# Attention data movement through DRAM scratch in fewer, larger DMAs, half-step interleaving of the row-maxima matmuls, and batch 1's output projection moved into the FFN loop

A Trainium2 kernel in raw Bass, reviewed for correctness before it was run.

## The reference

~~~python
import numpy as np
import jax
import jax.numpy as jnp
def _softmax(x, axis=-1):
    return jax.nn.softmax(x, axis=axis)
def _gelu(x):
    return jax.nn.gelu(x, approximate=True)
def _silu(x):
    return jax.nn.silu(x)
def _sigmoid(x):
    return jax.nn.sigmoid(x)
def _layernorm(x, axis=-1, eps=1e-05):
    m = jnp.mean(x, axis=axis, keepdims=True)
    v = jnp.var(x, axis=axis, keepdims=True)
    return (x - m) / jnp.sqrt(v + eps)
def _scatter_add(tgt, idx, src, axis=0):
    return tgt.at[idx].add(src)
def _segment_sum(src, seg, n):
    return jax.ops.segment_sum(src, seg, n)
kernel_name = 'mk_seq_postln_d1_jaxref_r4_859797'
def setup_inputs(seed: int=0):
    np.random.seed(seed)
    _w = jnp.asarray
    def _L0_attn_setup():
        import jax, jax.numpy as jnp
        import numpy as np
        B, T, D = (2, 512, 512)
        HQ, HKV = (32, 8)
        HD = D // HQ
        G = HQ // HKV
        ROPE_BASE = 10000.0
        def _rope(q, k):
            t, d = (q.shape[2], q.shape[3])
            inv_freq = 1.0 / ROPE_BASE ** (jnp.arange(0, d, 2, dtype=jnp.float32) / d)
            ang = jnp.arange(t, dtype=jnp.float32)[:, None] * inv_freq[None, :]
            cos = jnp.concatenate([jnp.cos(ang), jnp.cos(ang)], axis=-1)[None, None]
            sin = jnp.concatenate([jnp.sin(ang), jnp.sin(ang)], axis=-1)[None, None]
            def rot_half(x):
                x1, x2 = jnp.split(x, 2, axis=-1)
                return jnp.concatenate([-x2, x1], axis=-1)
            return (q * cos + rot_half(q) * sin, k * cos + rot_half(k) * sin)
        key = jax.random.key(seed)
        ks = jax.random.split(key, 5)
        s = 0.02
        x = jax.random.normal(ks[0], (B, T, D), dtype=jnp.float32)
        Wq = jax.random.normal(ks[1], (D, D), dtype=jnp.float32) * s
        Wk = jax.random.normal(ks[2], (HKV * HD, D), dtype=jnp.float32) * s
        Wv = jax.random.normal(ks[3], (HKV * HD, D), dtype=jnp.float32) * s
        Wo = jax.random.normal(ks[4], (D, D), dtype=jnp.float32) * s
        return {'x': x, 'Wq': Wq, 'bq': jnp.zeros((D,), jnp.float32), 'Wk': Wk, 'bk': jnp.zeros((HKV * HD,), jnp.float32), 'Wv': Wv, 'bv': jnp.zeros((HKV * HD,), jnp.float32), 'Wo': Wo, 'bo': jnp.zeros((D,), jnp.float32)}
    _L0_attn_in = _L0_attn_setup()
    def _L0_ffn_setup():
        import jax, jax.numpy as jnp
        import numpy as np
        HIDDEN = 512
        INTER = 1408
        B, S = (2, 512)
        def _ternary(key, shape):
            return jax.random.randint(key, shape, -1, 2).astype(jnp.float32)
        key = jax.random.key(seed)
        ks = jax.random.split(key, 7)
        x = jax.random.normal(ks[0], (B, S, HIDDEN), dtype=jnp.float32)
        gate_w = _ternary(ks[1], (INTER, HIDDEN))
        up_w = _ternary(ks[2], (INTER, HIDDEN))
        down_w = _ternary(ks[3], (HIDDEN, INTER))
        gate_s = jax.random.uniform(ks[4], (INTER,), minval=0.01, maxval=0.1, dtype=jnp.float32)
        up_s = jax.random.uniform(ks[5], (INTER,), minval=0.01, maxval=0.1, dtype=jnp.float32)
        down_s = jax.random.uniform(ks[6], (HIDDEN,), minval=0.01, maxval=0.1, dtype=jnp.float32)
        return {'x': x, 'gate_w': gate_w, 'up_w': up_w, 'down_w': down_w, 'gate_s': gate_s, 'up_s': up_s, 'down_s': down_s}
    _L0_ffn_in = _L0_ffn_setup()
    _d = {'L0_attn_x': _L0_attn_in['x'], 'L0_attn_Wq': _L0_attn_in['Wq'], 'L0_attn_bq': _L0_attn_in['bq'], 'L0_attn_Wk': _L0_attn_in['Wk'], 'L0_attn_bk': _L0_attn_in['bk'], 'L0_attn_Wv': _L0_attn_in['Wv'], 'L0_attn_bv': _L0_attn_in['bv'], 'L0_attn_Wo': _L0_attn_in['Wo'], 'L0_attn_bo': _L0_attn_in['bo'], 'L0_ffn_gate_w': _L0_ffn_in['gate_w'], 'L0_ffn_up_w': _L0_ffn_in['up_w'], 'L0_ffn_down_w': _L0_ffn_in['down_w'], 'L0_ffn_gate_s': _L0_ffn_in['gate_s'], 'L0_ffn_up_s': _L0_ffn_in['up_s'], 'L0_ffn_down_s': _L0_ffn_in['down_s']}
    _x0 = _d['L0_attn_x']
    _d['L0_attn_x'] = jax.random.normal(jax.random.fold_in(jax.random.key(seed), 1), (2, 1024, 512), dtype=_x0.dtype)
    del _x0
    return _d
def reference(L0_attn_x, L0_attn_Wq, L0_attn_bq, L0_attn_Wk, L0_attn_bk, L0_attn_Wv, L0_attn_bv, L0_attn_Wo, L0_attn_bo, L0_ffn_gate_w, L0_ffn_up_w, L0_ffn_down_w, L0_ffn_gate_s, L0_ffn_up_s, L0_ffn_down_s):
    def _L0_attn_ref(x, Wq, bq, Wk, bk, Wv, bv, Wo, bo):
        import jax, jax.numpy as jnp
        import numpy as np
        B, T, D = (2, 512, 512)
        HQ, HKV = (32, 8)
        HD = D // HQ
        G = HQ // HKV
        ROPE_BASE = 10000.0
        def _rope(q, k):
            t, d = (q.shape[2], q.shape[3])
            inv_freq = 1.0 / ROPE_BASE ** (jnp.arange(0, d, 2, dtype=jnp.float32) / d)
            ang = jnp.arange(t, dtype=jnp.float32)[:, None] * inv_freq[None, :]
            cos = jnp.concatenate([jnp.cos(ang), jnp.cos(ang)], axis=-1)[None, None]
            sin = jnp.concatenate([jnp.sin(ang), jnp.sin(ang)], axis=-1)[None, None]
            def rot_half(x):
                x1, x2 = jnp.split(x, 2, axis=-1)
                return jnp.concatenate([-x2, x1], axis=-1)
            return (q * cos + rot_half(q) * sin, k * cos + rot_half(k) * sin)
        b, t, _ = x.shape
        Q = (x @ Wq.T + bq).reshape(b, t, HQ, HD).transpose(0, 2, 1, 3)
        K = (x @ Wk.T + bk).reshape(b, t, HKV, HD).transpose(0, 2, 1, 3)
        V = (x @ Wv.T + bv).reshape(b, t, HKV, HD).transpose(0, 2, 1, 3)
        Q, K = _rope(Q, K)
        K = jnp.repeat(K, G, axis=1)
        V = jnp.repeat(V, G, axis=1)
        scores = jnp.einsum('bhqd,bhkd->bhqk', Q, K) / np.sqrt(HD).astype(np.float32)
        w = jax.nn.softmax(scores, axis=-1)
        attn = jnp.einsum('bhqk,bhkd->bhqd', w, V)
        out = attn.transpose(0, 2, 1, 3).reshape(b, t, D)
        return out @ Wo.T + bo
    def _L0_ffn_ref(x, gate_w, up_w, down_w, gate_s, up_s, down_s):
        import jax, jax.numpy as jnp
        import numpy as np
        HIDDEN = 512
        INTER = 1408
        B, S = (2, 512)
        def _ternary(key, shape):
            return jax.random.randint(key, shape, -1, 2).astype(jnp.float32)
        b, s, h = x.shape
        xf = x.reshape(b * s, h)
        g = jnp.einsum('th,ih->ti', xf, gate_w) * gate_s
        u = jnp.einsum('th,ih->ti', xf, up_w) * up_s
        hdn = jax.nn.silu(g) * u
        out = jnp.einsum('ti,hi->th', hdn, down_w) * down_s
        return out.reshape(b, s, -1)
    x = L0_attn_x
    x = _layernorm(x + _L0_attn_ref(x, L0_attn_Wq, L0_attn_bq, L0_attn_Wk, L0_attn_bk, L0_attn_Wv, L0_attn_bv, L0_attn_Wo, L0_attn_bo), axis=-1)
    x = _layernorm(x + _L0_ffn_ref(x, L0_ffn_gate_w, L0_ffn_up_w, L0_ffn_down_w, L0_ffn_gate_s, L0_ffn_up_s, L0_ffn_down_s), axis=-1)
    return x
_drawn_inputs = setup_inputs
def setup_inputs(seed=0):
    import zlib
    import numpy as np
    out = dict(_drawn_inputs(seed))
    spreads = {'L0_attn_bq': (0.0, 0.8),
     'L0_attn_bk': (0.0, 0.8),
     'L0_attn_bv': (0.0, 0.1),
     'L0_attn_bo': (0.0, 0.1)}
    factors = {'L0_attn_Wq': 8.0, 'L0_attn_Wk': 8.0, 'L0_attn_Wv': 6.824}
    for name, (base, spread) in spreads.items():
        noise = np.random.default_rng([zlib.crc32(name.encode()), seed]).standard_normal(out[name].shape)
        drawn = base * np.exp(spread * noise) if base else spread * noise
        out[name] = jnp.asarray(drawn.astype(out[name].dtype))
    for name, factor in factors.items():
        out[name] = (out[name] * factor).astype(out[name].dtype)
    return out
~~~

## The kernel before

This version passed the check below.

~~~python
from contextlib import ExitStack
import numpy as np
import concourse.bass as bass
import concourse.mybir as mybir
F32 = mybir.dt.float32
BF16 = mybir.dt.bfloat16
ALU = mybir.AluOpType
ACT = mybir.ActivationFunctionType
AX = mybir.AxisListType
B, T, D = 2, 1024, 512
NKV, HD, F = 8, 16, 1408
KT = D // 128
FI = F // 128
NG = B * NKV
LEAD = 3
NP_ = 8
QPART = (0, 0, 0, 1, 1, 2)
KPART = (0, 1, 2, 0, 1, 0)
class Count:
    def __init__(self, sem):
        self.sem, self.v = sem, 0
    def add(self, n=1):
        self.v += n
        return (self, self.v)
    def now(self):
        return (self, self.v)
class Queue:
    def __init__(self):
        self.items, self.seen = [], {}
    def wait(self, *points):
        for c, v in points:
            if v > self.seen.get(c, 0):
                self.seen[c] = v
                self.items.append(lambda e, c=c, v=v: e.wait_ge(c.sem, v))
    def do(self, fn, c=None, n=1):
        if c is None:
            self.items.append(fn)
            return None
        self.items.append(lambda e: fn(e).then_inc(c.sem, n))
        return c.add(n)
    def run(self, e):
        for f in self.items:
            f(e)
def post_ln_layer(nc, xT_d, x_d, wqk_d, wv_d, bqk_d, bv_d, wo_d, bo_d, wg_d, wu_d, wd_d, gs_d, us_d, ds_d,
                  cos_d, sin_d, id_d, out_d):
    mscr = nc.dram_tensor("mscr", [2, 96, 128], BF16, kind="Internal").ap()
    dscr = nc.dram_tensor("dscr", [8, 8, 1024], F32, kind="Internal").ap()
    rscr = nc.dram_tensor("rscr", [8, 8, 1024], F32, kind="Internal").ap()
    with ExitStack() as ctx:
        def sb(name, shape, dt=F32):
            return ctx.enter_context(nc.sbuf_tensor(name, shape, dt))
        def count(name):
            return Count(ctx.enter_context(nc.semaphore(name)))
        wo = sb("wo", [128, KT, 512])
        x1a = sb("x1a", [128, 8, 512])
        bo = sb("bo", [128, 512])
        ds = sb("ds", [128, 512])
        bv = sb("bv", [128, 128])
        bqk = sb("bqk", [128, 5])
        gs = sb("gs", [128, FI])
        us = sb("us", [128, FI])
        ident = sb("ident", [128, 128])
        identb = sb("identb", [128, 128], BF16)
        half = sb("half", [128, 8])
        st = sb("st", [128, 2, 6])
        mv = sb("mv", [128, 2, 2])
        ve = sb("ve", [128, 2, 2])
        nmx = sb("nmx", [128, 2, 32])
        rmx = sb("rmx", [128, 2, 32])
        mp = sb("mp", [128, 2, 96], BF16)
        mrow = sb("mrow", [96, 2, 128], BF16)
        dn = sb("dn", [128, 64])
        rn = sb("rn", [128, 64])
        A = sb("A", [128, 17152])
        wqk = A[:, 0:2560].rearrange("p (m k c) -> p m k c", m=5, k=KT)
        wv = A[:, 2560:3072].rearrange("p (k c) -> p k c", k=KT)
        xT = A[:, 3072:7168].rearrange("p (h k t) -> p h k t", h=2, k=KT)
        cosT = A[:, 7168:8192]
        sinT = A[:, 8192:9216]
        qraw = [A[:, 9216 + 1024 * i:10240 + 1024 * i] for i in range(2)]
        qrot = A[:, 11264:12288]
        QTp = [A[:, 12288 + 1536 * i:13824 + 1536 * i].bitcast(BF16).rearrange("p (a t) -> p a t", a=3)
               for i in range(2)]
        KTp = A[:, 15360:16896].bitcast(BF16).rearrange("p (a t) -> p a t", a=3)
        wg = A[:, 0:5632].rearrange("p (i k c) -> p i k c", i=FI, k=KT)
        wu = A[:, 5632:11264].rearrange("p (i k c) -> p i k c", i=FI, k=KT)
        wd = A[:, 11264:16896].rearrange("p (i c) -> p i c", i=FI)
        NB_ = 7680 + 512 * NP_ + 2208 + 1024 + 6144 + 1024
        Bn = sb("Bn", [128, NB_])
        o = 0
        Qt, Kt = [], []
        for i in range(3):
            Qt.append(Bn[:, o:o + 2048].bitcast(BF16).rearrange("p (g t) -> p g t", g=4))
            Kt.append(Bn[:, o + 2048:o + 2560].bitcast(BF16))
            o += 2560
        Pb = [Bn[:, o + 512 * i:o + 512 * i + 512] for i in range(NP_)]
        o += 512 * NP_
        Vflat = Bn[:, o:o + 2208]
        Vp = Bn[:, o:o + 2176].rearrange("p (b t v c) -> p b t v c", b=B, t=8, v=NKV)
        vo = o
        o += 2208
        pvs = [Bn[:, o + 512 * i:o + 512 * i + 512] for i in range(2)]
        o += 1024
        AT = [Bn[:, o + 1024 * i:o + 1024 * i + 1024] for i in range(6)]
        o += 6144
        RB = Bn[:, o:o + 1024]
        o += 1024
        assert o == NB_
        x1T = Bn[:, 0:8192].rearrange("p (b k t) -> p b k t", b=4, k=KT)
        fo = 8192
        sg = [Bn[:, fo + 512 * i:fo + 512 * i + 512] for i in range(2)]
        hT = [Bn[:, fo + 1024 + 512 * i:fo + 1536 + 512 * i] for i in range(3)]
        zz = [Bn[:, fo + 2560 + 512 * i:fo + 3072 + 512 * i] for i in range(4)]
        x1b = sb("x1b", [128, 8, 512])
        PSA = ctx.enter_context(nc.psum_tensor("PSA", [128, 4, 512], F32))
        PS2 = ctx.enter_context(nc.psum_tensor("PS2", [128, 2, 512], F32))
        PV = ctx.enter_context(nc.psum_tensor("PV", [128, 2, 512], F32))
        sp, pe, act, dve, pool = (Queue() for _ in range(5))
        def load(dst, src, name, q=sp):
            c = count(name)
            return q.do(lambda e: e.dma_start(dst, src), c, 16)
        r_wqk = [None] * 5
        r_xT = [[None, None], [None, None]]
        r_wqk[4] = load(wqk[:, 4], wqk_d[:, 4], "l_wk")
        r_xT[0][0] = load(xT[:, 0], xT_d[0, 0], "l_xT0")
        r_xT[0][1] = load(xT[:, 1], xT_d[0, 1], "l_xT1")
        r_bqk = load(bqk[:, :], bqk_d, "l_bqk")
        r_cos = load(cosT, cos_d, "l_cos")
        r_sin = load(sinT, sin_d, "l_sin")
        r_wqk[0] = load(wqk[:, 0], wqk_d[:, 0], "l_wq0")
        r_wv = load(wv, wv_d, "l_wv")
        r_bv = load(bv[:, :], bv_d, "l_bv")
        r_id = load(ident[:, :], id_d, "l_id2")
        for m in (1, 2, 3):
            r_wqk[m] = load(wqk[:, m], wqk_d[:, m], f"l_wq{m}")
        r_wo = load(wo[:, :, :], wo_d, "l_wo")
        r_bo = load(bo[:, :], bo_d, "l_bo")
        r_ds = load(ds[:, :], ds_d, "l_ds")
        r_gs = load(gs[:, :], gs_d, "l_gs")
        r_us = load(us[:, :], us_d, "l_us")
        c_x = [count(f"l_x{b}") for b in range(B)]
        r_x = [sp.do(lambda e: e.dma_start(x1a[:, :, :], x_d[0]), c_x[0], 16),
               sp.do(lambda e: e.dma_start(x1b[:, :, :], x_d[1]), c_x[1], 16)]
        x1 = [x1a[:, :, :], x1b[:, :, :]]
        c_cst = count("c_cst")
        dve.do(lambda e: e.memset(Vflat, 1.0), c_cst)
        for i in range(3):
            dve.do(lambda e, i=i: e.memset(Kt[i][96:99, :], 1.0), c_cst)
        r_cst = dve.do(lambda e: e.memset(half[:, :], -0.5), c_cst)
        c_idb = count("c_idb")
        act.wait(r_id)
        r_idb = act.do(lambda e: e.copy(identb[:, :], ident[:, :]), c_idb)
        c_xb = count("c_xb")
        r_xb = []
        def add_bo(b):
            pool.wait(r_x[b], r_bo)
            for t in range(8):
                v = pool.do(lambda e, t=t: e.tensor_tensor(x1[b][:, t, :], x1[b][:, t, :], bo[:, :], ALU.add), c_xb)
            r_xb.append(v)
        c_fill = count("c_fill")
        c_rel = [count("c_rel0"), count("c_rel1")]
        ring = [0]
        def slot():
            s = ring[0] % 2
            ring[0] += 1
            pe.wait(c_rel[s].now())
            return s, PSA[:, 2 * s:2 * s + 2, :]
        c_ev = count("c_ev")
        c_rot = count("c_rot")
        c_rp = count("c_rp")
        c_hm = count("c_hm")
        c_lp = count("c_lp")
        c_rep = [count(f"c_rep{i}") for i in range(3)]
        c_v = count("c_v")
        qn = [0]
        free_raw = [(), ()]
        free_rot = [()]
        free_parts = {0: [], 1: [], "k": []}
        r_parts = {}
        last_xT = {}
        def project(b, m, fast):
            s, ps = slot()
            pe.wait(r_wqk[m])
            for h in range(2):
                pe.wait(r_xT[b][h])
                for k in range(KT):
                    last = h == 1 and k == KT - 1
                    r = pe.do(lambda e, h=h, k=k: e.matmul(ps[:, h, :], wqk[:, m, k, :], xT[:, h, k, :],
                                                           start=(k == 0), stop=(k == KT - 1)),
                              c_fill if last else None)
            last_xT[b] = r
            i = qn[0] % 2
            qn[0] += 1
            raw = qraw[i]
            act.wait(r, r_bqk, *free_raw[i])
            r_ev = act.do(lambda e: e.activation(raw.rearrange("p (a t) -> p a t", a=2), ps, ACT.Identity,
                                                 bias=bqk[:, m:m + 1]), c_rel[s])
            sp.wait(r_ev, *free_rot[0])
            sp.do(lambda e: e.dma_start(qrot[0:64, :], raw[64:128, :]), c_rot, 16)
            r_rot = sp.do(lambda e: e.dma_start(qrot[64:128, :], raw[0:64, :]), c_rot, 16)
            q = dve if fast else pool
            q.wait(r_ev, r_rot, r_cos, r_sin)
            q.do(lambda e: e.tensor_tensor(raw, raw, cosT, ALU.mult), c_rp)
            r = q.do(lambda e: e.tensor_tensor(qrot, qrot, sinT, ALU.mult), c_rp)
            q.wait(r)
            r = q.do(lambda e: e.tensor_tensor(raw, raw, qrot, ALU.add), c_rp)
            key = "k" if m == 4 else m % 2
            dst = KTp if m == 4 else QTp[m % 2]
            yield
            act.wait(r, *free_parts[key])
            free_parts[key] = []
            r = act.do(lambda e: e.copy(dst[:, 0, :], raw), c_hm)
            yield
            dve.wait(r)
            r = dve.do(lambda e: e.tensor_tensor(qrot, raw, dst[:, 0, :], ALU.subtract), c_lp)
            free_raw[i] = (r,)
            yield
            act.wait(r)
            r = act.do(lambda e: e.copy(dst[:, 1, :], qrot), c_hm)
            yield
            dve.wait(r)
            r = dve.do(lambda e: e.tensor_tensor(dst[:, 2, :], qrot, dst[:, 1, :], ALU.subtract), c_lp)
            free_rot[0] = (r,)
            r_parts[b, m] = r
        def values(b):
            s, ps = slot()
            pe.wait(r_wv)
            for t in range(8):
                pe.wait(r_xT[b][t // 4])
                for k in range(KT):
                    last = t == 7 and k == KT - 1
                    r = pe.do(lambda e, t=t, k=k: e.matmul(
                        ps[:, t // 4, 128 * (t % 4):128 * (t % 4) + 128],
                        xT[:, t // 4, k, 128 * (t % 4):128 * (t % 4) + 128], wv[:, k, :],
                        start=(k == 0), stop=(k == KT - 1)), c_fill if last else None)
            last_xT[b] = r
            dve.wait(r, r_bv, r_cst)
            for h in range(2):
                dve.do(lambda e, h=h: e.tensor_tensor(
                    Vp[:, b, 4 * h:4 * h + 4, :, 0:HD],
                    ps[:, h, :].rearrange("p (t v c) -> p t v c", t=4, v=NKV),
                    bv[:, :].rearrange("p (o v c) -> p o v c", o=1, v=NKV).to_broadcast([128, 4, NKV, HD]),
                    ALU.add), c_v if h == 0 else c_rel[s])
            return c_rel[s].now()
        c_mr = [count(f"c_mr{i}") for i in range(3)]
        r_s2last = {}
        r_rep = {}
        def gather(n):
            b, kv = divmod(n, NKV)
            i = n % 3
            if n >= 3:
                sp.wait(r_s2last[n - 3])
            sp.wait(r_parts[b, 4])
            for j in range(6):
                v = sp.do(lambda e, j=j: e.dma_start(Kt[i][16 * j:16 * j + 16, :], KTp[kv:128:8, KPART[j], :]),
                          c_rep[i], 16)
            sp.wait(r_parts[b, kv // 2])
            src = QTp[(kv // 2) % 2]
            for g in range(4):
                for j in range(6):
                    v = sp.do(lambda e, j=j, g=g: e.dma_start(Qt[i][16 * j:16 * j + 16, g, :],
                                                              src[4 * (kv % 2) + g:128:8, QPART[j], :]),
                              c_rep[i], 16)
            r_rep[n] = v
            free_parts["k"].append(v)
            free_parts[(kv // 2) % 2].append(v)
        c_mx = count("c_mx")
        c_ms = count("c_ms")
        c_mrow = count("c_mrow")
        c_md = [count(f"c_md{i}") for i in range(2)]
        r_mx = {}
        r_mp = {}
        r_mr = {}
        r_mread = [(), ()]
        def maxima(n, g, qt):
            i = n % 3
            s, ps = slot()
            pe.wait(r_rep[n])
            for h in range(2):
                r = pe.do(lambda e, h=h: e.matmul(ps[:, h, :], Qt[i][0:96, g, 128 * qt:128 * qt + 128],
                                                  Kt[i][0:96, 512 * h:512 * h + 512], start=True, stop=True),
                          c_fill if h == 1 else None)
            dve.wait(r)
            if (g, qt) == (0, 0) and n >= 2:
                dve.wait(r_mp[n - 2])
            r_mx[n] = dve.do(lambda e: e.tensor_reduce(nmx[:, n % 2, 8 * g + qt:8 * g + qt + 1], ps, AX.XY,
                                                       ALU.max, negate=True), c_rel[s])
            r_mxs[n, s] = r_mx[n]
        r_mxs = {}
        def split_max(n):
            a, r_, m = nmx[:, n % 2, :], rmx[:, n % 2, :], mp[:, n % 2, :].rearrange("p (g a t) -> p g a t", g=4, a=3)
            av, rv = a.rearrange("p (g t) -> p g t", g=4), r_.rearrange("p (g t) -> p g t", g=4)
            dve.wait(r_mxs[n, 0], r_mxs[n, 1])
            if n >= 2:
                dve.wait(r_trd[n - 2])
            for k in range(2):
                src = av if k == 0 else rv
                r = dve.do(lambda e, k=k, src=src: e.tensor_copy(m[:, :, k, :], src), c_ms)
                dve.wait(r)
                dst = rv if k == 0 else m[:, :, 2, :]
                r = dve.do(lambda e, k=k, src=src, dst=dst: e.tensor_tensor(dst, src, m[:, :, k, :], ALU.subtract),
                           c_ms)
                dve.wait(r)
            r_mp[n] = r
        r_trd = {}
        def turn_max(n):
            s, ps = slot()
            pe.wait(r_mp[n], r_idb)
            pb = ps[0:96, 0, 0:64].bitcast(BF16)
            r = pe.do(lambda e: e.transpose(pb, mp[:, n % 2, :], identb[:, :]), c_fill)
            r_trd[n] = r
            dve.wait(r)
            if n >= 2:
                dve.wait(r_mw[n - 2])
            r = dve.do(lambda e: e.tensor_copy(mrow[:, n % 2, :], pb), c_rel[s])
            sp.wait(r)
            if n >= 2:
                sp.wait(r_mr[n - 2])
            r = sp.do(lambda e: e.dma_start(mscr[n % 2], mrow[:, n % 2, :]), c_md[n % 2], 16)
            r_mw[n] = r
            sp.wait(r)
            i = n % 3
            r_mr[n] = sp.do(lambda e: e.dma_start(
                Qt[i][96:99, :, :], mscr[n % 2].rearrange("(g a t) c -> a g (t c)", g=4, a=3)), c_mr[i], 16)
        r_mw = {}
        c_s2 = count("c_s2")
        c_exp = count("c_exp")
        c_pv = count("c_pv")
        c_pve = count("c_pve")
        s2n = [0]
        r_exp = {}
        r_pv = {}
        r_vp = {}
        r_pve = {}
        c_num = [count(f"c_num{i}") for i in range(2)]
        c_dr = count("c_dr")
        c_rc = count("c_rc")
        c_rw = count("c_rw")
        c_rb = count("c_rb")
        c_at = count("c_at")
        r_at = {}
        r_num = {}
        r_pj = {}
        r_den = {}
        def scores(n, qh, kt, g):
            i = n % 3
            c = s2n[0]
            s2n[0] += 1
            if c >= 2:
                pe.wait(r_exp[c - 2])
            pe.wait(r_mr[n], r_rep[n])
            r = pe.do(lambda e: e.matmul(PS2[:, c % 2, :], Kt[i][0:99, 128 * kt:128 * kt + 128],
                                         Qt[i][0:99, g, 512 * qh:512 * qh + 512], start=True, stop=True), c_s2)
            r_s2last[n] = r
            act.wait(r)
            if c >= NP_:
                act.wait(r_pv[(c - NP_) // 4])
            r_exp[c] = act.do(lambda e: e.activation(Pb[c % NP_], PS2[:, c % 2, :], ACT.Exp, scale=0.25), c_exp)
        def weigh(u):
            n, w = divmod(u, 16)
            qh, kt = divmod(w, 8)
            b, kv = divmod(n, NKV)
            bank = (2 * n + qh) % 2
            if kt == 0:
                pe.wait(r_vp[b])
                if 2 * n + qh >= 2:
                    pe.wait(r_pve[2 * n + qh - 2])
            for g in range(4):
                c = 4 * u + g
                pe.wait(r_exp[c])
                r = pe.do(lambda e, g=g, c=c: e.matmul(
                    PV[32 * g:32 * g + 32, bank, :],
                    Bn[:, vo + ((b * 8 + kt) * NKV + kv) * 17:vo + ((b * 8 + kt) * NKV + kv) * 17 + 32],
                    Pb[c % NP_], start=(kt == 0), stop=(kt == 7), tile_position=(0, 32 * g)),
                    c_pv if g == 3 else None)
            r_pv[u] = r
            if kt == 7:
                finish(n, qh, r)
        def finish(n, qh, r):
            b, kv = divmod(n, NKV)
            h = 2 * n + qh
            kc = b * 4 + kv // 2
            at = AT[kc % 6]
            act.wait(r)
            if h >= 2:
                act.wait(*r_num[h - 2])
            r_pve[h] = act.do(lambda e: e.copy(pvs[h % 2], PV[:, h % 2, :]), c_pve)
            sp.wait(r_pve[h])
            if kc >= 6:
                sp.wait(r_pj[0])
            for g in range(4):
                v = sp.do(lambda e, g=g: e.dma_start(
                    at[64 * (kv % 2) + 16 * g:64 * (kv % 2) + 16 * g + 16, 512 * qh:512 * qh + 512],
                    pvs[h % 2][32 * g:32 * g + 16, :]), c_num[h % 2], 16)
            d = sp.do(lambda e: e.dma_start(dscr[kc, 4 * (kv % 2):4 * (kv % 2) + 4, 512 * qh:512 * qh + 512],
                                            pvs[h % 2][16:128:32, :]), c_num[h % 2], 16)
            r_num[h] = (d,)
            if kv % 2 == 1 and qh == 1:
                sp.wait(*r_num[h - 1], *r_num[h])
                if kc >= 1:
                    sp.wait(r_recip[kc - 1])
                r = sp.do(lambda e: e.dma_start(dn[:, :], dscr[kc].rearrange("h (a c) -> (h a) c", c=64)), c_dr, 16)
                dve_later.append((kc, r))
        r_recip = {}
        r_rw = {}
        dve_later = []
        def reciprocals():
            while dve_later:
                kc, r = dve_later.pop(0)
                dve.wait(r)
                if kc >= 1:
                    dve.wait(r_rw[kc - 1])
                r_recip[kc] = dve.do(lambda e: e.reciprocal(rn[:, :], dn[:, :]), c_rc)
                sp.wait(r_recip[kc])
                r = sp.do(lambda e: e.dma_start(rscr[kc].rearrange("h (a c) -> (h a) c", c=64), rn[:, :]), c_rw, 16)
                r_rw[kc] = r
                sp.wait(r)
                if kc >= 1:
                    sp.wait(r_at[kc - 1])
                for h in range(8):
                    r = sp.do(lambda e, h=h: e.dma_start(
                        RB[16 * h:16 * h + 16, :], rscr[kc, h:h + 1, :].to_broadcast([16, 1024])), c_rb, 16)
                at = AT[kc % 6]
                pool.wait(r, r_num[4 * kc][0], r_num[4 * kc + 1][0], r_num[4 * kc + 2][0], r_num[4 * kc + 3][0])
                r_at[kc] = pool.do(lambda e: e.tensor_tensor(at, at, RB, ALU.mult), c_at)
        c_y = count("c_y")
        c_st = count("c_st")
        c_ve = count("c_ve")
        c_x1 = count("c_x1")
        r_x1 = {}
        def normalise(dst, src, r_src, done, then):
            dve.wait(*r_src, *last_ln)
            for j in range(2):
                r = dve.do(lambda e, j=j: e.bn_stats(st[:, j, :], src[j]), c_st)
            dve.wait(r)
            for j in range(2):
                r = dve.do(lambda e, j=j: e.bn_aggr(mv[:, j, :], st[:, j, :]), c_st)
            pool.wait(r, r_cst)
            r = pool.do(lambda e: e.tensor_scalar(ve[:, 0, :], mv[:, :, 1], 1e-5, None, ALU.add), c_ve)
            pool.wait(r)
            r = pool.do(lambda e: e.tensor_tensor(ve[:, 1, :], ve[:, 0, :], half[:, 0:2], ALU.pow), c_ve)
            yield
            dve.wait(r)
            for j in range(2):
                r = dve.do(lambda e, j=j: e.tensor_scalar(dst[j], src[j], mv[:, j, 0:1], ve[:, 1, j:j + 1],
                                                          ALU.subtract, ALU.mult), done)
            last_ln[:] = [r]
            then(r)
        last_ln = []
        def out_project(b, t2):
            s, ps = slot()
            pe.wait(r_wo)
            for j in range(2):
                t = 2 * t2 + j
                for k in range(KT):
                    kc = 4 * b + k
                    pe.wait(r_at[kc])
                    r = pe.do(lambda e, j=j, k=k, t=t, kc=kc: e.matmul(
                        ps[:, j, :], AT[kc % 6][:, 128 * t:128 * t + 128], wo[:, k, :],
                        start=(k == 0), stop=(k == KT - 1)), c_fill if (j, k) == (1, KT - 1) else None)
            r_pj[b] = r
            y = x1[b][:, 2 * t2:2 * t2 + 2, :]
            dve.wait(r, r_xb[b])
            r = dve.do(lambda e: e.tensor_tensor(y, y, ps, ALU.add), c_rel[s])
            rows = [x1[b][:, 2 * t2 + j, :] for j in range(2)]
            yield from normalise(rows, rows, [r], c_x1, lambda r: r_x1.__setitem__((b, t2), r))
        def whole(*gens):
            for g in gens:
                for _ in g:
                    pass
        def spread(gen, n, w, step):
            def go():
                try:
                    next(gen)
                except StopIteration:
                    return
                at = cur[0] + step
                background.setdefault(divmod(at, 16), []).append(go)
            background.setdefault((n, w), []).append(go)
        cur = [0]
        whole(project(0, 4, True), project(0, 0, True))
        r_vp[0] = values(0)
        gather(0)
        gather(1)
        background = {}
        def put(n, w, f):
            background.setdefault((n, w), []).append(f)
        stream = []
        for n in range(NG):
            stream += [(n, g, qt) for g in range(4) for qt in range(8)]
        pos = [0]
        def advance(k):
            for _ in range(k):
                if pos[0] < len(stream):
                    n, g, qt = stream[pos[0]]
                    if g == 0 and qt == 0:
                        pass
                    maxima(n, g, qt)
                    pos[0] += 1
                    if (g, qt) == (3, 7):
                        split_max(n)
                        turns.append(n)
                    elif (g, qt) == (0, 1) and turns:
                        turn_max(turns.pop(0))
        turns = []
        for k in range(32):
            advance(1)
            if k == 12:
                whole(project(0, 1, True))
        advance(2)
        while turns:
            turn_max(turns.pop(0))
        advance(2 * LEAD - 2)
        add_bo(0)
        add_bo(1)
        for m in (2, 3):
            spread(project(0, m, False), 2 * m - 3, 4, 2)
        def load_b1():
            sp.wait(last_xT[0])
            for h in range(2):
                r_xT[1][h] = load(xT[:, h], xT_d[1, h], f"l_xTb{h}")
        put(4, 0, load_b1)
        spread(project(1, 4, False), 5, 4, 2)
        spread(project(1, 0, False), 5, 14, 2)
        put(6, 14, lambda: r_vp.__setitem__(1, values(1)))
        for m in (1, 2, 3):
            spread(project(1, m, False), 2 * m + 5, 4, 2)
        r_w = {}
        def load_ffn():
            sp.wait(last_xT[1], r_parts[1, 3], r_rep[NG - 1])
            for i in range(FI):
                for nm, dst, src in (("g", wg, wg_d), ("u", wu, wu_d), ("d", wd, wd_d)):
                    r_w[nm, i] = load(dst[:, i], src[:, i], f"l_w{nm}{i}")
        for t2 in range(4):
            spread(out_project(0, t2), 9, 1 + 4 * t2, 2)
        for n in range(NG):
            if n + 2 < NG:
                put(n, 3 if n != 6 else 10, lambda n=n: gather(n + 2))
        put(14, 2, load_ffn)
        U = 16 * NG
        for u in range(U + 1):
            if u < U:
                n, w = divmod(u, 16)
                qh, kt = divmod(w, 8)
                for g in (0, 1):
                    scores(n, qh, kt, g)
                advance(1)
                for g in (2, 3):
                    scores(n, qh, kt, g)
                advance(1)
            if u >= 1:
                weigh(u - 1)
            if u < U:
                cur[0] = u
                if w == 3 or u == U - 1:
                    reciprocals()
                for f in background.get((n, w), []):
                    f()
                while pos[0] >= len(stream) and turns:
                    turn_max(turns.pop(0))
        reciprocals()
        tail = [out_project(1, t2) for t2 in range(4)]
        for g in tail:
            next(g)
            whole(g)
        c_xt = count("c_xt")
        r_xt = {}
        free_b = [r_exp[4 * U - 1], r_pv[U - 1]]
        def turn_x1(tb, pair):
            b = tb // 2
            t2 = 2 * (tb % 2) + pair
            s, ps = slot()
            pe.wait(r_x1[b, t2], r_id)
            for j in range(2):
                for k in range(KT):
                    r = pe.do(lambda e, j=j, k=k: e.transpose(ps[:, j, 128 * k:128 * k + 128],
                                                              x1[b][:, 2 * t2 + j, 128 * k:128 * k + 128],
                                                              ident[:, :]), c_fill if (j, k) == (1, KT - 1) else None)
            act.wait(r, *free_b)
            for j in range(2):
                c0 = 256 * pair + 128 * j
                r = act.do(lambda e, j=j, c0=c0: e.copy(x1T[:, tb, :, c0:c0 + 128],
                                                        ps[:, j, :].rearrange("p (k c) -> p k c", k=KT)),
                           c_xt if j == 0 else c_rel[s])
            r_xt[tb] = r_xt.get(tb, []) + [r]
        c_sg = count("c_sg")
        c_dn = count("c_dn")
        c_z = count("c_z")
        c_o = count("c_o")
        c_out = [count(f"c_out{i}") for i in range(4)]
        r_h = {}
        r_sgf = {}
        r_dn = {}
        r_zf = {}
        r_zd = [(), ()]
        def gate_up(tb, i):
            s, ps = slot()
            pe.wait(r_w["g", i], r_w["u", i], *r_xt[tb])
            for j, w in ((0, wg), (1, wu)):
                for k in range(KT):
                    r = pe.do(lambda e, j=j, w=w, k=k: e.matmul(ps[:, j, :], w[:, i, k, :], x1T[:, tb, k, :],
                                                                start=(k == 0), stop=(k == KT - 1)),
                              c_fill if (j, k) == (1, KT - 1) else None)
            q = tb * FI + i
            act.wait(r, r_gs, *free_b)
            if q >= 2:
                act.wait(r_h[q - 2])
            r = act.do(lambda e: e.activation(sg[q % 2], ps[:, 0, :], ACT.Silu, scale=gs[:, i:i + 1]), c_sg)
            dve.wait(r, r_us)
            if q >= 3:
                dve.wait(r_dn[q - 3])
            r_h[q] = dve.do(lambda e: e.scalar_tensor_tensor(out=hT[q % 3], in0=ps[:, 1, :], scalar=us[:, i:i + 1],
                                                             in1=sg[q % 2], op0=ALU.mult, op1=ALU.mult), c_rel[s])
        def bank(t):
            return PS2[:, t, :] if t < 2 else PV[:, t - 2, :]
        def down(tb, i):
            q = tb * FI + i
            pe.wait(r_h[q], r_w["d", i])
            if i == 0:
                pe.wait(*(free_b + [r_pve[2 * NG - 1], r_pve[2 * NG - 2]] if tb == 0 else r_zf[tb - 1]))
            for t in range(4):
                r = pe.do(lambda e, t=t: e.matmul(bank(t), hT[q % 3][:, 128 * t:128 * t + 128], wd[:, i, :],
                                                  start=(i == 0), stop=(i == FI - 1)), c_dn if t == 3 else None)
            r_dn[q] = r
        def second_norm(tb):
            b = tb // 2
            r_zf[tb] = []
            dve.wait(r_dn[tb * FI + FI - 1], r_ds)
            for t in range(4):
                dve.wait(*r_zd[t // 2])
                r = dve.do(lambda e, t=t: e.tensor_tensor(zz[t], bank(t), ds[:, :], ALU.mult), c_z)
                r_zf[tb].append(r)
            for p in range(2):
                for j in range(2):
                    t = 2 * p + j
                    xt = x1[b][:, 4 * (tb % 2) + t, :]
                    dve.wait(r_zf[tb][t])
                    r = dve.do(lambda e, t=t, xt=xt: e.tensor_tensor(zz[t], zz[t], xt, ALU.add), c_z)
                rows = [zz[2 * p], zz[2 * p + 1]]
                got = []
                whole(normalise(rows, rows, [r], c_o, got.append))
                sp.wait(got[0])
                t0 = 512 * tb + 256 * p
                for j in range(2):
                    v = sp.do(lambda e, j=j, t0=t0, p=p: e.dma_start(
                        out_d[t0 + 128 * j:t0 + 128 * j + 128, :], zz[2 * p + j]), c_out[p], 16)
                r_zd[p] = (v,)
        for pair in range(2):
            turn_x1(0, pair)
        seq = [(tb, i) for tb in range(4) for i in range(FI)]
        for k, (tb, i) in enumerate(seq):
            gate_up(tb, i)
            if i in (4, 6) and tb < 3:
                turn_x1(tb + 1, 0 if i == 4 else 1)
            if k >= 1:
                down(*seq[k - 1])
                if seq[k - 1][1] == FI - 1:
                    second_norm(seq[k - 1][0])
        down(*seq[-1])
        second_norm(3)
        sp.wait(c_out[0].now(), c_out[1].now(), c_num[0].now(), c_num[1].now(), c_rw.now(), c_md[0].now(), c_md[1].now())
        block = ctx.enter_context(nc.Block())
        @block.sync
        def _(e):
            sp.run(e)
        @block.tensor
        def _(e):
            pe.run(e)
        @block.scalar
        def _(e):
            act.run(e)
        @block.vector
        def _(e):
            dve.run(e)
        @block.gpsimd
        def _(e):
            pool.run(e)
def kernel(**inputs):
    import concourse.bacc as bacc
    from concourse.bass_utils import run_bass_kernel_spmd
    g = {k: np.asarray(v) for k, v in inputs.items()}
    x = g["L0_attn_x"]
    perm = np.array([16 * h + 8 * a + d for a in range(2) for d in range(8) for h in range(8)])
    wqk = np.concatenate([g["L0_attn_Wq"].reshape(4, 128, D)[:, perm], g["L0_attn_Wk"][perm][None]])
    bqk = np.concatenate([g["L0_attn_bq"].reshape(4, 128)[:, perm], g["L0_attn_bk"][perm][None]])
    rows = lambda v, n=128: np.ascontiguousarray(np.broadcast_to(v[None, :], (n, v.shape[0])))
    inv = (np.float32(1) / np.power(np.float32(10000), np.arange(0, 16, 2, dtype=np.float32) / np.float32(16)))
    ang = (inv.astype(np.float32)[:, None] * np.arange(T, dtype=np.float32)[None]).astype(np.float64)
    cos, sin = np.cos(ang).astype(np.float32), np.sin(ang).astype(np.float32)
    cosT = np.concatenate([np.repeat(cos, 8, 0)] * 2)
    sinT = np.concatenate([np.repeat(-sin, 8, 0), np.repeat(sin, 8, 0)])
    arrays = {
        "xT": x.transpose(0, 2, 1).reshape(B, KT, 128, 2, 512).transpose(0, 3, 2, 1, 4),
        "x": x.reshape(B, 8, 128, D).transpose(0, 2, 1, 3),
        "wqk": wqk.reshape(5, 128, KT, 128).transpose(3, 0, 2, 1),
        "wv": g["L0_attn_Wv"].reshape(128, KT, 128).transpose(2, 1, 0),
        "bqk": bqk.T,
        "bv": rows(g["L0_attn_bv"]),
        "wo": g["L0_attn_Wo"].T.reshape(KT, 128, D).transpose(1, 0, 2),
        "bo": rows(g["L0_attn_bo"]),
        "wg": g["L0_ffn_gate_w"].reshape(FI, 128, KT, 128).transpose(3, 0, 2, 1),
        "wu": g["L0_ffn_up_w"].reshape(FI, 128, KT, 128).transpose(3, 0, 2, 1),
        "wd": g["L0_ffn_down_w"].reshape(D, FI, 128).transpose(2, 1, 0),
        "gs": g["L0_ffn_gate_s"].reshape(FI, 128).T,
        "us": g["L0_ffn_up_s"].reshape(FI, 128).T,
        "ds": rows(g["L0_ffn_down_s"]),
        "cosT": cosT,
        "sinT": sinT,
        "ident": np.eye(128, dtype=np.float32),
    }
    arrays = {f"in_{k}": np.ascontiguousarray(v) for k, v in arrays.items()}
    nc = bacc.Bacc("TRN2", target_bir_lowering=False, num_devices=1)
    args = [nc.dram_tensor(k, v.shape, mybir.dt.from_np(v.dtype), kind="ExternalInput").ap()
            for k, v in arrays.items()]
    out = nc.dram_tensor("out_dram", (B * T, D), F32, kind="ExternalOutput").ap()
    post_ln_layer(nc, *args, out)
    r = run_bass_kernel_spmd(nc, [arrays], core_ids=[0])
    return r.results[0]["out_dram"].reshape(B, T, D)
~~~

## The change

The change cuts the number of small DMAs. The bf16 Q/K parts are stored once per projection into `pscr` and gathered from there. The PV results go whole into `vscr`, and numerators, denominators and reciprocal broadcasts then move in one transfer each per head group. The maxima matmuls become a generator that places one half after each score matmul, so the tensor engine alternates evenly between the two streams. Batch 1's output projection runs between the first FFN gate/up steps, so the FFN can start before the last attention group is finished.

~~~diff
--- before.py
+++ after.py
@@ -43,9 +43,10 @@
             f(e)
 def post_ln_layer(nc, xT_d, x_d, wqk_d, wv_d, bqk_d, bv_d, wo_d, bo_d, wg_d, wu_d, wd_d, gs_d, us_d, ds_d,
                   cos_d, sin_d, id_d, out_d):
     mscr = nc.dram_tensor("mscr", [2, 96, 128], BF16, kind="Internal").ap()
-    dscr = nc.dram_tensor("dscr", [8, 8, 1024], F32, kind="Internal").ap()
+    pscr = nc.dram_tensor("pscr", [3, 3, 128, 1024], BF16, kind="Internal").ap()
+    vscr = nc.dram_tensor("vscr", [8, 256, 1024], F32, kind="Internal").ap()
     rscr = nc.dram_tensor("rscr", [8, 8, 1024], F32, kind="Internal").ap()
     with ExitStack() as ctx:
         def sb(name, shape, dt=F32):
             return ctx.enter_context(nc.sbuf_tensor(name, shape, dt))
@@ -175,8 +176,10 @@
         qn = [0]
         free_raw = [(), ()]
         free_rot = [()]
         free_parts = {0: [], 1: [], "k": []}
+        free_scr = [[], [], []]
+        c_parts = [count(f"c_parts{i}") for i in range(3)]
         r_parts = {}
         last_xT = {}
         def project(b, m, fast):
             s, ps = slot()
@@ -220,9 +223,13 @@
             yield
             dve.wait(r)
             r = dve.do(lambda e: e.tensor_tensor(dst[:, 2, :], qrot, dst[:, 1, :], ALU.subtract), c_lp)
             free_rot[0] = (r,)
-            r_parts[b, m] = r
+            d = 2 if m == 4 else m % 2
+            sp.wait(r, *free_scr[d])
+            free_scr[d] = []
+            r_parts[b, m] = sp.do(lambda e: e.dma_start(pscr[d].rearrange("a p t -> p a t"), dst), c_parts[d], 16)
+            free_parts[key] = [r_parts[b, m]]
         def values(b):
             s, ps = slot()
             pe.wait(r_wv)
             for t in range(8):
@@ -250,21 +257,20 @@
             i = n % 3
             if n >= 3:
                 sp.wait(r_s2last[n - 3])
             sp.wait(r_parts[b, 4])
+            h0 = 4 * (kv % 2)
+            ks = pscr[2].rearrange("a (r h) t -> a r h t", h=8)[:, :, kv, :]
+            qs = pscr[(kv // 2) % 2].rearrange("a (r h) t -> a r h t", h=8)[:, :, h0:h0 + 4, :]
+            for r0, n_ in ((0, 3), (3, 2), (5, 1)):
+                for j in range(r0, r0 + n_):
+                    sp.do(lambda e, j=j: e.dma_start(Kt[i][16 * j:16 * j + 16, :], ks[KPART[j]]), c_rep[i], 16)
+            sp.wait(r_parts[b, kv // 2])
             for j in range(6):
-                v = sp.do(lambda e, j=j: e.dma_start(Kt[i][16 * j:16 * j + 16, :], KTp[kv:128:8, KPART[j], :]),
-                          c_rep[i], 16)
-            sp.wait(r_parts[b, kv // 2])
-            src = QTp[(kv // 2) % 2]
-            for g in range(4):
-                for j in range(6):
-                    v = sp.do(lambda e, j=j, g=g: e.dma_start(Qt[i][16 * j:16 * j + 16, g, :],
-                                                              src[4 * (kv % 2) + g:128:8, QPART[j], :]),
-                              c_rep[i], 16)
+                v = sp.do(lambda e, j=j: e.dma_start(Qt[i][16 * j:16 * j + 16, :, :], qs[QPART[j]]), c_rep[i], 16)
             r_rep[n] = v
-            free_parts["k"].append(v)
-            free_parts[(kv // 2) % 2].append(v)
+            free_scr[2].append(v)
+            free_scr[(kv // 2) % 2].append(v)
         c_mx = count("c_mx")
         c_ms = count("c_ms")
         c_mrow = count("c_mrow")
         c_md = [count(f"c_md{i}") for i in range(2)]
@@ -279,8 +285,10 @@
             for h in range(2):
                 r = pe.do(lambda e, h=h: e.matmul(ps[:, h, :], Qt[i][0:96, g, 128 * qt:128 * qt + 128],
                                                   Kt[i][0:96, 512 * h:512 * h + 512], start=True, stop=True),
                           c_fill if h == 1 else None)
+                if h == 0:
+                    yield
             dve.wait(r)
             if (g, qt) == (0, 0) and n >= 2:
                 dve.wait(r_mp[n - 2])
             r_mx[n] = dve.do(lambda e: e.tensor_reduce(nmx[:, n % 2, 8 * g + qt:8 * g + qt + 1], ps, AX.XY,
@@ -385,23 +393,23 @@
             if h >= 2:
                 act.wait(*r_num[h - 2])
             r_pve[h] = act.do(lambda e: e.copy(pvs[h % 2], PV[:, h % 2, :]), c_pve)
             sp.wait(r_pve[h])
-            if kc >= 6:
-                sp.wait(r_pj[0])
-            for g in range(4):
-                v = sp.do(lambda e, g=g: e.dma_start(
-                    at[64 * (kv % 2) + 16 * g:64 * (kv % 2) + 16 * g + 16, 512 * qh:512 * qh + 512],
-                    pvs[h % 2][32 * g:32 * g + 16, :]), c_num[h % 2], 16)
-            d = sp.do(lambda e: e.dma_start(dscr[kc, 4 * (kv % 2):4 * (kv % 2) + 4, 512 * qh:512 * qh + 512],
-                                            pvs[h % 2][16:128:32, :]), c_num[h % 2], 16)
-            r_num[h] = (d,)
+            rows = slice(128 * (kv % 2), 128 * (kv % 2) + 128)
+            v = sp.do(lambda e: e.dma_start(vscr[kc, rows, 512 * qh:512 * qh + 512], pvs[h % 2]), c_num[h % 2], 16)
+            r_num[h] = (v,)
             if kv % 2 == 1 and qh == 1:
                 sp.wait(*r_num[h - 1], *r_num[h])
                 if kc >= 1:
                     sp.wait(r_recip[kc - 1])
-                r = sp.do(lambda e: e.dma_start(dn[:, :], dscr[kc].rearrange("h (a c) -> (h a) c", c=64)), c_dr, 16)
+                src = vscr[kc].rearrange("(h r) t -> h r t", r=32)
+                r = sp.do(lambda e: e.dma_start(dn[:, :], src[:, 16, :].rearrange("h (a c) -> h a c", c=64)), c_dr, 16)
                 dve_later.append((kc, r))
+                if kc >= 6:
+                    sp.wait(r_pj[0])
+                r_nr[kc] = sp.do(lambda e: e.dma_start(at, src[:, 0:16, :]), c_nr, 16)
+        c_nr = count("c_nr")
+        r_nr = {}
         r_recip = {}
         r_rw = {}
         dve_later = []
         def reciprocals():
@@ -416,13 +424,12 @@
                 r_rw[kc] = r
                 sp.wait(r)
                 if kc >= 1:
                     sp.wait(r_at[kc - 1])
-                for h in range(8):
-                    r = sp.do(lambda e, h=h: e.dma_start(
-                        RB[16 * h:16 * h + 16, :], rscr[kc, h:h + 1, :].to_broadcast([16, 1024])), c_rb, 16)
+                r = sp.do(lambda e: e.dma_start(
+                    RB, rscr[kc].rearrange("(h o) t -> h o t", o=1).to_broadcast([8, 16, 1024])), c_rb, 16)
                 at = AT[kc % 6]
-                pool.wait(r, r_num[4 * kc][0], r_num[4 * kc + 1][0], r_num[4 * kc + 2][0], r_num[4 * kc + 3][0])
+                pool.wait(r, r_nr[kc])
                 r_at[kc] = pool.do(lambda e: e.tensor_tensor(at, at, RB, ALU.mult), c_at)
         c_y = count("c_y")
         c_st = count("c_st")
         c_ve = count("c_ve")
@@ -487,31 +494,28 @@
             background.setdefault((n, w), []).append(f)
         stream = []
         for n in range(NG):
             stream += [(n, g, qt) for g in range(4) for qt in range(8)]
-        pos = [0]
+        def steps():
+            for n, g, qt in stream:
+                yield from maxima(n, g, qt)
+                if (g, qt) == (3, 7):
+                    split_max(n)
+                    turns.append(n)
+                elif (g, qt) == (0, 1) and turns:
+                    turn_max(turns.pop(0))
+                yield
+        halves = steps()
         def advance(k):
             for _ in range(k):
-                if pos[0] < len(stream):
-                    n, g, qt = stream[pos[0]]
-                    if g == 0 and qt == 0:
-                        pass
-                    maxima(n, g, qt)
-                    pos[0] += 1
-                    if (g, qt) == (3, 7):
-                        split_max(n)
-                        turns.append(n)
-                    elif (g, qt) == (0, 1) and turns:
-                        turn_max(turns.pop(0))
+                next(halves, None)
         turns = []
         for k in range(32):
-            advance(1)
+            advance(2)
             if k == 12:
                 whole(project(0, 1, True))
-        advance(2)
-        while turns:
-            turn_max(turns.pop(0))
-        advance(2 * LEAD - 2)
+        advance(4)
+        advance(4 * LEAD - 4)
         add_bo(0)
         add_bo(1)
         for m in (2, 3):
             spread(project(0, m, False), 2 * m - 3, 4, 2)
@@ -541,29 +545,22 @@
         for u in range(U + 1):
             if u < U:
                 n, w = divmod(u, 16)
                 qh, kt = divmod(w, 8)
-                for g in (0, 1):
+                for g in range(4):
                     scores(n, qh, kt, g)
-                advance(1)
-                for g in (2, 3):
-                    scores(n, qh, kt, g)
-                advance(1)
+                    advance(1)
             if u >= 1:
                 weigh(u - 1)
             if u < U:
                 cur[0] = u
                 if w == 3 or u == U - 1:
                     reciprocals()
                 for f in background.get((n, w), []):
                     f()
-                while pos[0] >= len(stream) and turns:
+                if n == NG - 2 and w == 15 - LEAD:
                     turn_max(turns.pop(0))
         reciprocals()
-        tail = [out_project(1, t2) for t2 in range(4)]
-        for g in tail:
-            next(g)
-            whole(g)
         c_xt = count("c_xt")
         r_xt = {}
         free_b = [r_exp[4 * U - 1], r_pv[U - 1]]
         def turn_x1(tb, pair):
@@ -649,8 +646,10 @@
             turn_x1(0, pair)
         seq = [(tb, i) for tb in range(4) for i in range(FI)]
         for k, (tb, i) in enumerate(seq):
             gate_up(tb, i)
+            if tb == 0 and i in (3, 5, 7, 9):
+                whole(out_project(1, (i - 3) // 2))
             if i in (4, 6) and tb < 3:
                 turn_x1(tb + 1, 0 if i == 4 else 1)
             if k >= 1:
                 down(*seq[k - 1])
~~~

## The check

The check is the build for the chip, then a run in the instruction-level simulator with its race detector on. The run must end, and the outputs must be finite and agree with the reference within bounds. The ways it can end:

A. it passes
B. a data race: two accesses to the same memory (SBUF, PSUM or DRAM) that nothing orders, a PSUM bank conflict among them
C. a semaphore race: a wait that different increments can meet, or an increment or clear that is not ordered with a wait and can change what the wait sees
D. deadlock or hang: instructions wait on each other for ever, whether the build finds the cycle, the simulator stops, or the run times out
E. NaN or inf turns up in an output or on the way
F. wrong values: finite, but they differ from the reference by more than the check allows
G. a read of memory that was never written or still holds another tile's data, or an access out of bounds
H. the build refuses the kernel: no space, an operand or instruction that the hardware rules do not allow, or a check of the builder such as low-precision accumulation
I. the chip stops the program with an error

## The review, before the run

**`pscr` and the gathers.** The store waits for the DVE result and for `free_scr[d]`. Every gather waits for `r_parts`. Old and new contents do not cross: gather(7) is at (5,3) and the batch 1 K store at (5,12); gather(5) is at (3,3) and the next `pscr[0]` store at (6,6). `free_parts[key] = [r_parts[b, m]]` protects `QTp`/`KTp`. The `(r h)` view with h=8 selects the same rows as the old stride-8 slices. Each gather adds 12×16 to `c_rep[i]`, and only the total is waited for. Safe.

**Half-open PSUM slots.** `maxima` yields after taking a slot and before recording its release, so two further `slot()` calls at that point would reuse the slot too early. Each item takes exactly two `next` calls. Advances come as 64, 4 and 8 before the loop and four per `u`, so no item is open when `weigh` or background work runs. Safe.

**Turns.** 38 items precede the loop. Item 511 falls at u=236, which is (14,12), where the explicit `turn_max(turns.pop(0))` finds `[15]`. Safe.

**`vscr`, `dn`, `at`, `RB`.** All 128 rows of `PV` are written, so `vscr` is full and finite. Waiting for `r_num[h-1]` and `r_num[h]` covers all four stores, because `c_num[h%2]` is cumulative and store h follows store h-2 through ACT. AT slots 0 and 1 are rewritten only after `r_pj[0]`. `RB` waits for `r_at[kc-1]`, and `dn` for `r_recip[kc-1]`. Head and row order match the old layout.

**Shapes.** `dn`, `at` and `RB` now pair a 2-D SBUF side with a 3-D DRAM side: [128,64] with [8,16,64], and [128,1024] with [8,16,1024]. Element order agrees. If the builder demanded equal shapes, it would refuse these.

**FFN overlap.** `AT` starts at column 15008 of `Bn`, and FFN buffers end at 12800. `wo` and `x1b` are separate tensors. r_x1[1,0] and r_x1[1,1] are recorded at i=3 and 5 of block 0, before block 1 turns them. All waits name earlier emissions, so no cycle is visible.

**`c_nr`, the least trusted place.** One semaphore counts all eight numerator loads: `r_nr[kc] = sp.do(lambda e: e.dma_start(at, src[:, 0:16, :]), c_nr, 16)`. Only Pool waits on it, in `pool.wait(r, r_nr[kc])`, with thresholds 16, 32, …, 128. A middle threshold is sound only if load kc is complete before load kc+1 is issued.

SP does not wait for `r_nr[kc]`. It waits for `r_at[kc]` only in `reciprocals()` for kc+1, after load kc+1 has been issued.

For small kc another path closes the gap. A projection's rope runs on Pool after `r_at[kc]`, and its final `pscr` store makes SP wait for the chain behind it. These stores are at (3,12), (5,12), (7,12), (9,12) and (11,12). They order loads 0→1 up to 4→5.

No projection remains after (11,12). `r_at[5]` is queued at (12,3), and load 6 is issued at (14,0). In between, SP waits only on scores, `r_pve`, `r_num`, `r_recip[5]`, the `rscr` store, `r_at[4]`, `r_parts`, the waits of `turn_max` and the old `r_pj[0]`. None of these waits for `r_nr[5]` or follows Pool's wait for it.

Pool's wait for 96 can therefore be met by load 5's 16 or by load 6's 16. The same holds for 112 with loads 6 and 7. The Trainium skill's DMA page ("DMA: Bandwidth & Descriptors") says that completion is not FIFO per issuing engine, and warns about two in-flight DMAs sharing one semaphore. The timing gap is large, so values would probably be right, but nothing orders the increments. The neighbouring counters `c_num`, `c_dr`, `c_rb` and `c_mr` are all ordered or split.

**Numerics.** Arithmetic is unchanged.

Chances: A 27%, B 4%, C 54%, D 1%, E 1%, F 2%, G 1%, H 9%, I 1%.

Forecast: C

## The result

The version failed with a semaphore race.

~~~text
SemaphoreRace: SP (I-538) increments semaphore 157:c_nr from 96 to 112 and is not ordered after Pool (I-10667)'s wait for it >= 96, which can be met by SP (I-483) (incremented it to 96) and also by this update: on hardware the wait may pass after either.
~~~

## The repair

A later version passed the same check. Against the failing version:

~~~diff
--- before.py
+++ after.py
@@ -406,8 +406,8 @@
                 dve_later.append((kc, r))
                 if kc >= 6:
                     sp.wait(r_pj[0])
-                r_nr[kc] = sp.do(lambda e: e.dma_start(at, src[:, 0:16, :]), c_nr, 16)
-        c_nr = count("c_nr")
+                r_nr[kc] = sp.do(lambda e: e.dma_start(at, src[:, 0:16, :]), c_nr[kc % 2], 16)
+        c_nr = [count(f"c_nr{i}") for i in range(2)]
         r_nr = {}
         r_recip = {}
         r_rw = {}
~~~

## Why

The fault lies in one new counter. `c_nr = count("c_nr")` serves all eight numerator loads, issued by `r_nr[kc] = sp.do(lambda e: e.dma_start(at, src[:, 0:16, :]), c_nr, 16)`. Load kc raises the semaphore from 16·kc to 16·(kc+1). The only reader is Pool, in `pool.wait(r, r_nr[kc])`.

The message gives 96 and 112. Load 5 ends at 16·6 = 96 and load 6 at 16·7 = 112. So the wait is Pool's wait for load 5, I-483 is load 5, and I-538 is load 6.

**Order on SP.** `finish(11, 1)` is emitted by `weigh(191)` at u = 192, which is (12,0), and issues load 5. `reciprocals()` at (12,3) then queues Pool's wait for 96 and the multiply `r_at[5]`. `finish(13, 1)` comes from `weigh(223)` at u = 224, which is (14,0), and issues load 6.

Between those points SP waits neither for `r_nr[5]` nor for anything that follows Pool's wait:

- `sp.wait(r_at[kc - 1])` at (12,3) is for `r_at[4]`.
- `sp.wait(r_at[5])` comes only at (14,3), after load 6.
- The remaining waits concern PV stores, maxima, score matmuls, reciprocals, the `pscr` store of (11,12) that `gather(14)` needs, and the old `r_pj[0]`.

For the detector, either load's increments may therefore bring the count to 96.

**Why the tool names 96 and not a smaller value.** The `pscr` store that ends a later `project(...)` makes SP wait for DVE work. That work follows ACT work, which follows the rope on Pool, queued after the earlier `r_at`. Such stores at (3,12), (5,12), (7,12), (9,12) and (11,12) stand between loads 0 and 1, up to 4 and 5. After (11,12) there is no projection. By the same reading the pair 6 and 7 (threshold 112) was open too, but the message shows only one pair.

The previous version had no such counter. Pool waited on `r_num`, whose counters are split by `h % 2`. ACT's `act.wait(*r_num[h - 2])` also orders the DMAs of one h after the completion of those of h-2, which use the same counter.

**The repair.** `c_nr = [count(f"c_nr{i}") for i in range(2)]` and `c_nr[kc % 2]` put neighbouring loads on different semaphores. Now load kc+2 is the next increment after load kc. Before it, in SP order, stands `sp.wait(r_at[kc - 1])` in the `reciprocals()` call for kc+1, which waits for `r_at[kc]`. Pool can produce `r_at[kc]` only after its wait for load kc has passed.

For load 5 the threshold becomes 48 on `c_nr1`. The next increment there is load 7, issued at u = 256, after `sp.wait(r_at[5])` at (14,3). Load 6 reaches 64 on `c_nr0`, and nothing increments that semaphore afterwards.

This is a cure: each threshold can be met only by its own load. It adds no wait and keeps the overlap. All changed lines of the repair belong to it.

What the run does not settle is whether load 5 could in practice still be in flight at (14,0).

## On a chip

The Trainium skill's page "DMA: Bandwidth & Descriptors" says completion is not FIFO per issuing engine, and reports a trn2 case of stale data where two DMAs in flight shared a semaphore. The code puts two whole values of n of work between the loads; no chip run is shown.

## The review in hindsight

The review named the right fault, down to the values. The deciding step was to ask of `c_nr` what makes load kc complete before load kc+1 is issued, and to answer it for each pair rather than once for the loop. It noticed that `sp.wait(r_at[kc - 1])` runs one group too late, in "`reciprocals()` for kc+1, after load kc+1 has been issued".

It then looked for an indirect order and found one in the projection stores, up to (11,12). That left thresholds 96 and 112 open, and the tool named the 96 pair. Stopping at "the projections order it" would have missed the fault.

The chance it kept for a build refusal over the 2-D and 3-D shapes did not come true: the simulator ran, and the repaired version passed with those transfers unchanged.

## What to carry to other kernels

When several DMAs share one semaphore and a consumer waits for a middle value, look for a wait on the issuing engine that places each DMA beyond that value after the completion of those it counts, or after the consumer's wait. Check every trip: an order supplied by unrelated work, such as a projection's store, ends when that work ends, so the last trips need an order or a count of their own. If a wait already orders DMA k+2 after the consumer's wait for DMA k, two semaphores used in turn remove this ambiguity without a new wait; reuse of the buffers is a separate check.
